# Tensor-engine ordering between the depthwise stage, the next image's grouped convolution and the query stage in a fused convolution and focused-attention kernel

A Trainium2 kernel in raw Bass, reviewed for correctness before it was run.

## The reference

~~~python
import numpy as np
import jax
import jax.numpy as jnp
def _softmax(x, axis=-1):
    return jax.nn.softmax(x, axis=axis)
def _gelu(x):
    return jax.nn.gelu(x, approximate=True)
def _silu(x):
    return jax.nn.silu(x)
def _sigmoid(x):
    return jax.nn.sigmoid(x)
def _layernorm(x, axis=-1, eps=1e-5):
    m = jnp.mean(x, axis=axis, keepdims=True)
    v = jnp.var(x, axis=axis, keepdims=True)
    return (x - m) / jnp.sqrt(v + eps)
def _scatter_add(tgt, idx, src, axis=0):
    return tgt.at[idx].add(src)
def _segment_sum(src, seg, n):
    return jax.ops.segment_sum(src, seg, n)
kernel_name = 'mk_conv_preact_d2_conv_nchw256_23fb9d'
def setup_inputs(seed: int = 0):
    np.random.seed(seed)
    _w = jnp.asarray
    def _rec_inputs():
        import jax
        import jax.numpy as jnp
        _gk = jax.random.key(seed)
        x = -0.0003929 + 0.9999 * jax.random.normal(jax.random.fold_in(_gk, 1), (16, 256, 64, 64), jnp.float32)
        return x
    x = _rec_inputs()
    def _L0_conv_setup():
        import jax, jax.numpy as jnp
        import numpy as np
        import math
        def _rotate_one(kernel, angle):
            kH, kW = (kernel.shape[2], kernel.shape[3])
            cy, cx = ((kH - 1) / 2.0, (kW - 1) / 2.0)
            y = jnp.arange(kH, dtype=kernel.dtype) - cy
            x = jnp.arange(kW, dtype=kernel.dtype) - cx
            yy, xx = jnp.meshgrid(y, x, indexing='ij')
            c, s = (jnp.cos(angle), jnp.sin(angle))
            x_rot = xx * c + yy * s + cx
            y_rot = -xx * s + yy * c + cy
            x0 = jnp.clip(jnp.floor(x_rot), 0, kW - 2)
            y0 = jnp.clip(jnp.floor(y_rot), 0, kH - 2)
            x1 = x0 + 1
            y1 = y0 + 1
            w00 = (x1 - x_rot) * (y1 - y_rot)
            w01 = (x1 - x_rot) * (y_rot - y0)
            w10 = (x_rot - x0) * (y1 - y_rot)
            w11 = (x_rot - x0) * (y_rot - y0)
            x0i = x0.astype(jnp.int32)
            y0i = y0.astype(jnp.int32)
            x1i = x1.astype(jnp.int32)
            y1i = y1.astype(jnp.int32)
            return w00 * kernel[..., y0i, x0i] + w01 * kernel[..., y1i, x0i] + w10 * kernel[..., y0i, x1i] + w11 * kernel[..., y1i, x1i]
        key = jax.random.key(seed)
        ks = jax.random.split(key, 6)
        B, C, H, W = (16, 256, 64, 64)
        G, Cg, K = (8, 32, 3)
        HID = C // 4
        fan_out = Cg * K * K
        return {'x': jax.random.normal(ks[0], (B, C, H, W), jnp.float32), 'base_kernel': jax.random.normal(ks[1], (G, Cg, Cg, K, K), jnp.float32) * np.sqrt(2.0 / fan_out), 'ap_w1': jax.random.normal(ks[2], (HID, C), jnp.float32) * np.sqrt(1.0 / C), 'ap_b1': jnp.zeros((HID,), jnp.float32), 'ap_w2': jax.random.normal(ks[3], (G, HID), jnp.float32) * np.sqrt(1.0 / HID), 'ap_b2': jnp.zeros((G,), jnp.float32), 'meta_w1': jax.random.normal(ks[4], (HID, C), jnp.float32) * np.sqrt(1.0 / C), 'meta_b1': jnp.zeros((HID,), jnp.float32), 'meta_w2': jax.random.normal(ks[5], (C, HID), jnp.float32) * np.sqrt(1.0 / HID), 'meta_b2': jnp.zeros((C,), jnp.float32)}
    _L0_conv_all = _L0_conv_setup()
    _L0_conv_in = {k: v for k, v in _L0_conv_all.items() if k in ('base_kernel', 'ap_w1', 'ap_b1', 'ap_w2', 'ap_b2', 'meta_w1', 'meta_b1', 'meta_w2', 'meta_b2', )}
    del _L0_conv_all
    def _L1_conv_setup():
        import jax, jax.numpy as jnp
        import numpy as np
        from jax import lax
        NUM_HEADS = 8
        FOCUSING_FACTOR = 3.0
        KERNEL_SIZE = 5
        key = jax.random.key(seed)
        ks = jax.random.split(key, 9)
        B, C, H, W = (16, 256, 64, 64)
        s = 0.02
        return {'x': jax.random.normal(ks[0], (B, C, H, W), dtype=jnp.float32), 'Wq': jax.random.normal(ks[1], (C, C), dtype=jnp.float32) * s, 'bq': jax.random.normal(ks[2], (C,), dtype=jnp.float32) * s, 'Wkv': jax.random.normal(ks[3], (2 * C, C), dtype=jnp.float32) * s, 'bkv': jax.random.normal(ks[4], (2 * C,), dtype=jnp.float32) * s, 'Wproj': jax.random.normal(ks[5], (C, C), dtype=jnp.float32) * s, 'bproj': jax.random.normal(ks[6], (C,), dtype=jnp.float32) * s, 'dwc_w': jax.random.normal(ks[7], (C // NUM_HEADS, 1, KERNEL_SIZE, KERNEL_SIZE), dtype=jnp.float32) * s, 'dwc_b': jax.random.normal(ks[8], (C // NUM_HEADS,), dtype=jnp.float32) * s, 'scale_param': jnp.zeros((1, 1, C), dtype=jnp.float32)}
    _L1_conv_all = _L1_conv_setup()
    _L1_conv_in = {k: v for k, v in _L1_conv_all.items() if k in ('Wq', 'bq', 'Wkv', 'bkv', 'Wproj', 'bproj', 'dwc_w', 'dwc_b', 'scale_param', )}
    del _L1_conv_all
    return {
        "x": x,
        "L0_conv_base_kernel": _L0_conv_in["base_kernel"],
        "L0_conv_ap_w1": _L0_conv_in["ap_w1"],
        "L0_conv_ap_b1": _L0_conv_in["ap_b1"],
        "L0_conv_ap_w2": _L0_conv_in["ap_w2"],
        "L0_conv_ap_b2": _L0_conv_in["ap_b2"],
        "L0_conv_meta_w1": _L0_conv_in["meta_w1"],
        "L0_conv_meta_b1": _L0_conv_in["meta_b1"],
        "L0_conv_meta_w2": _L0_conv_in["meta_w2"],
        "L0_conv_meta_b2": _L0_conv_in["meta_b2"],
        "L1_conv_Wq": _L1_conv_in["Wq"],
        "L1_conv_bq": _L1_conv_in["bq"],
        "L1_conv_Wkv": _L1_conv_in["Wkv"],
        "L1_conv_bkv": _L1_conv_in["bkv"],
        "L1_conv_Wproj": _L1_conv_in["Wproj"],
        "L1_conv_bproj": _L1_conv_in["bproj"],
        "L1_conv_dwc_w": _L1_conv_in["dwc_w"],
        "L1_conv_dwc_b": _L1_conv_in["dwc_b"],
        "L1_conv_scale_param": _L1_conv_in["scale_param"],
    }
def reference(x, L0_conv_base_kernel, L0_conv_ap_w1, L0_conv_ap_b1, L0_conv_ap_w2, L0_conv_ap_b2, L0_conv_meta_w1, L0_conv_meta_b1, L0_conv_meta_w2, L0_conv_meta_b2, L1_conv_Wq, L1_conv_bq, L1_conv_Wkv, L1_conv_bkv, L1_conv_Wproj, L1_conv_bproj, L1_conv_dwc_w, L1_conv_dwc_b, L1_conv_scale_param):
    import jax
    import jax.numpy as jnp
    def _L0_conv_ref(x, base_kernel, ap_w1, ap_b1, ap_w2, ap_b2, meta_w1, meta_b1, meta_w2, meta_b2):
        import jax, jax.numpy as jnp
        import numpy as np
        import math
        def _rotate_one(kernel, angle):
            kH, kW = (kernel.shape[2], kernel.shape[3])
            cy, cx = ((kH - 1) / 2.0, (kW - 1) / 2.0)
            y = jnp.arange(kH, dtype=kernel.dtype) - cy
            x = jnp.arange(kW, dtype=kernel.dtype) - cx
            yy, xx = jnp.meshgrid(y, x, indexing='ij')
            c, s = (jnp.cos(angle), jnp.sin(angle))
            x_rot = xx * c + yy * s + cx
            y_rot = -xx * s + yy * c + cy
            x0 = jnp.clip(jnp.floor(x_rot), 0, kW - 2)
            y0 = jnp.clip(jnp.floor(y_rot), 0, kH - 2)
            x1 = x0 + 1
            y1 = y0 + 1
            w00 = (x1 - x_rot) * (y1 - y_rot)
            w01 = (x1 - x_rot) * (y_rot - y0)
            w10 = (x_rot - x0) * (y1 - y_rot)
            w11 = (x_rot - x0) * (y_rot - y0)
            x0i = x0.astype(jnp.int32)
            y0i = y0.astype(jnp.int32)
            x1i = x1.astype(jnp.int32)
            y1i = y1.astype(jnp.int32)
            return w00 * kernel[..., y0i, x0i] + w01 * kernel[..., y1i, x0i] + w10 * kernel[..., y0i, x1i] + w11 * kernel[..., y1i, x1i]
        B, C, H, W = x.shape
        G, Cg = (base_kernel.shape[0], base_kernel.shape[1])
        K = base_kernel.shape[-1]
        pad = (K - 1) // 2
        pooled = x.mean(axis=(2, 3))
        h = jax.nn.relu(pooled @ ap_w1.T + ap_b1)
        angles = jnp.tanh(h @ ap_w2.T + ap_b2) * (math.pi / 4)
        rot = jax.vmap(jax.vmap(_rotate_one), in_axes=(None, 0))(base_kernel, angles)
        w = rot.reshape(B * C, Cg, K, K)
        out = jax.lax.conv_general_dilated(x.reshape(1, B * C, H, W), w, window_strides=(1, 1), padding=[(pad, pad), (pad, pad)], dimension_numbers=('NCHW', 'OIHW', 'NCHW'), feature_group_count=B * G)
        feat = out.reshape(B, C, H, W)
        m = jax.nn.relu(pooled @ meta_w1.T + meta_b1)
        mod = jax.nn.sigmoid(m @ meta_w2.T + meta_b2)
        return feat * mod[:, :, None, None]
    def _L1_conv_ref(x, Wq, bq, Wkv, bkv, Wproj, bproj, dwc_w, dwc_b, scale_param):
        import jax, jax.numpy as jnp
        import numpy as np
        from jax import lax
        NUM_HEADS = 8
        FOCUSING_FACTOR = 3.0
        KERNEL_SIZE = 5
        B, C, H, W = x.shape
        nh = NUM_HEADS
        hd = C // nh
        N = H * W
        num = int(round(N ** 0.5))
        xt = x.reshape(B, C, N).transpose(0, 2, 1)
        q = xt @ Wq.T + bq
        kv = xt @ Wkv.T + bkv
        k, v = (kv[..., :C], kv[..., C:])
        scale = jax.nn.softplus(scale_param)
        q = (jax.nn.relu(q) + 1e-06) / scale
        k = (jax.nn.relu(k) + 1e-06) / scale
        q_norm = jnp.linalg.norm(q, axis=-1, keepdims=True)
        k_norm = jnp.linalg.norm(k, axis=-1, keepdims=True)
        q = q ** FOCUSING_FACTOR
        k = k ** FOCUSING_FACTOR
        q = q / jnp.linalg.norm(q, axis=-1, keepdims=True) * q_norm
        k = k / jnp.linalg.norm(k, axis=-1, keepdims=True) * k_norm
        def split_heads(t):
            return t.reshape(B, N, nh, hd).transpose(0, 2, 1, 3).reshape(B * nh, N, hd)
        q, k, v = (split_heads(q), split_heads(k), split_heads(v))
        z = 1.0 / (jnp.einsum('bic,bc->bi', q, k.sum(axis=1)) + 1e-06)
        kv_state = jnp.einsum('bjc,bjd->bcd', k, v)
        out = jnp.einsum('bic,bcd->bid', q, kv_state) * z[..., None]
        fm = v.transpose(0, 2, 1).reshape(B * nh, hd, num, num)
        fm = lax.conv_general_dilated(fm, dwc_w, window_strides=(1, 1), padding=[(KERNEL_SIZE // 2, KERNEL_SIZE // 2)] * 2, dimension_numbers=('NCHW', 'OIHW', 'NCHW'), feature_group_count=hd) + dwc_b[None, :, None, None]
        fm = fm.reshape(B * nh, hd, N).transpose(0, 2, 1)
        out = out + fm
        out = out.reshape(B, nh, N, hd).transpose(0, 2, 1, 3).reshape(B, N, C)
        out = out @ Wproj.T + bproj
        return out.transpose(0, 2, 1).reshape(B, C, H, W)
    def _gn(v, G=32, eps=1e-5):
        B_, C_, H_, W_ = v.shape
        g = v.reshape(B_, G, C_ // G, H_, W_)
        m = jnp.mean(g, axis=(2, 3, 4), keepdims=True)
        s = jnp.var(g, axis=(2, 3, 4), keepdims=True)
        return ((g - m) / jnp.sqrt(s + eps)).reshape(v.shape)
    def _ln_c(v, eps=1e-6):
        m = jnp.mean(v, axis=1, keepdims=True)
        s = jnp.var(v, axis=1, keepdims=True)
        return (v - m) / jnp.sqrt(s + eps)
    def _ln_t(v, eps=1e-5):
        m = jnp.mean(v, axis=-1, keepdims=True)
        s = jnp.var(v, axis=-1, keepdims=True)
        return (v - m) / jnp.sqrt(s + eps)
    def _to_tokens(v):
        B_, C_, H_, W_ = v.shape
        return v.reshape(B_, C_, H_ * W_).transpose(0, 2, 1)
    def _from_tokens(t, like):
        B_, C_, H_, W_ = like.shape
        return t.transpose(0, 2, 1).reshape(B_, C_, H_, W_)
    x = x + _L0_conv_ref(_gn(x), L0_conv_base_kernel, L0_conv_ap_w1, L0_conv_ap_b1, L0_conv_ap_w2, L0_conv_ap_b2, L0_conv_meta_w1, L0_conv_meta_b1, L0_conv_meta_w2, L0_conv_meta_b2)
    x = x + _L1_conv_ref(_gn(x), L1_conv_Wq, L1_conv_bq, L1_conv_Wkv, L1_conv_bkv, L1_conv_Wproj, L1_conv_bproj, L1_conv_dwc_w, L1_conv_dwc_b, L1_conv_scale_param)
    return x
_drawn_inputs = setup_inputs
def setup_inputs(seed=0):
    import zlib
    import numpy as np
    out = dict(_drawn_inputs(seed))
    spreads = {'L0_conv_ap_b1': (0.0, 0.306),
     'L0_conv_ap_b2': (0.0, 0.267),
     'L0_conv_meta_b1': (0.0, 0.468),
     'L0_conv_meta_b2': (0.0, 0.275),
     'L1_conv_scale_param': (0.0, 0.8)}
    factors = {'L0_conv_ap_w1': 8.0,
     'L0_conv_meta_w1': 8.0,
     'L0_conv_meta_w2': 3.506,
     'L1_conv_Wq': 8.0,
     'L1_conv_bq': 36.529,
     'L1_conv_Wkv': 5.61,
     'L1_conv_bkv': 8.0,
     'L1_conv_Wproj': 4.52,
     'L1_conv_bproj': 3.29,
     'L1_conv_dwc_w': 6.798,
     'L1_conv_dwc_b': 8.0}
    for name, (base, spread) in spreads.items():
        noise = np.random.default_rng([zlib.crc32(name.encode()), seed]).standard_normal(out[name].shape)
        drawn = base * np.exp(spread * noise) if base else spread * noise
        out[name] = jnp.asarray(drawn.astype(out[name].dtype))
    for name, factor in factors.items():
        out[name] = (out[name] * factor).astype(out[name].dtype)
    return out
~~~

## The kernel before

This version failed with a data race:

~~~text
PsumBankConflict: PSUM bank conflict (core 0): PE WRITE(VAB) and the earlier Activation READ(VAB) both use PSUM bank 3, partitions 0-31, and nothing orders them: the earlier instruction is Activation instruction #255 and engine PE is only synchronized with Activation instructions through #254. Two engines may not access one 2048-byte PSUM bank within the same 32-partition quadrant at the same time, reads included and whether or not their bytes overlap (here partitions 0-127 on Activation and 0-127 on PE): the bank is one single-ported RAM per partition and the hardware does not arbitrate. On trn2 the NEFF runs to completion and NRT reports TRAINIUM_NC_ERROR_TYPE_PSUM_COLLISION (NRT_EXEC_COMPLETED_WITH_ERR, code 1004), a colliding read can return corrupted data and a colliding Activation or DVE write is mostly dropped; measured for every pairing of a PE write, an Activation read or write and a DVE read or write in one block, clean across quadrants and across banks. Order the two with a semaphore wait, or put them on different banks. (neuron-cc's scheduler fences such pairs, in a pass concourse does not run; Tile serializes the accesses to each PSUM bank.)
[cut]
~~~

Parts that the change does not touch are left out, as marked.

~~~python
import concourse.bass as bass
from concourse import mybir
from contextlib import ExitStack
def conv_then_focused_attention(
    nc: bass.Bass,
    x: bass.AP,
    conv_w: bass.AP,
    mlp_w1: bass.AP,
    mlp_b1: bass.AP,
    mlp_w2: bass.AP,
    mlp_b2: bass.AP,
    wqkv: bass.AP,
    bqkv: bass.AP,
    head_scale: bass.AP,
    wproj: bass.AP,
    bproj: bass.AP,
    dw_rows: bass.AP,
    dw_taps: bass.AP,
    dw_b: bass.AP,
    out: bass.AP,
):
    f32, f16, bf16 = mybir.dt.float32, mybir.dt.float16, mybir.dt.bfloat16
    ALU = mybir.AluOpType
    ACT = mybir.ActivationFunctionType
    AX = mybir.AxisListType
    RMAX = bass.bass_isa.ReduceOp.max
    B, C, N = x.shape
    P = 128
    HALVES = C // P
    IMG = 64
    UNIT = 512
    NU = N // UNIT
    TPU = UNIT // P
    NT = N // P
    HD = 32
    HEADS = C // HD
    HPH = HEADS // HALVES
    TAPS = 9
    STRIP = 16
    NS = IMG // STRIP
    SROWS, SCOLS = STRIP + 2, IMG + 2
    PROWS = SROWS // 2
    NPARTS = 2 * HALVES * NS
    CHUNKS = 2 * HALVES * NS
    PAIRS = 2 * NU
    XS = 64.0
    GN_EPS = 1e-5
    FOCUS_EPS = 1e-6
    TINY = 1e-30
    KVC = P + HPH
    QUARTER_PI = 0.7853981633974483
    HALF_PI = 1.5707963267948966
    ctx = ExitStack()
    with ctx:
        def sb(name, shape, dt=f32):
            return ctx.enter_context(nc.sbuf_tensor(name, shape, dt))
        def pb(name):
            return ctx.enter_context(nc.psum_tensor(name, [P, 512], f32))
        def sem(name):
            return ctx.enter_context(nc.semaphore(name))
        X = sb("X", [P, HALVES, N])
        XHL = sb("XHL", [P, 2, HALVES, N], f16)
        V = sb("V", [P, HD, 2, NT * HEADS], f16)
        FM = V[:, :, :, :].rearrange("p c a n -> p (c a n)").bitcast(f32).rearrange("p (c n) -> p c n", c=HD)
        TP = sb("TP", [P, HD, 3, 2, P], f16)
        WQ = sb("WQ", [P, 2, HALVES, 3 * C], f16)
        BQ = sb("BQ", [P, 3 * C], f16)
        ONES = sb("ONES", [P, P], f16)
        WP = sb("WP", [P, 2, HALVES, C], f16)
        FL = sb("FL", [P, C])
        BD = sb("BD", [P, 2, HALVES, TAPS, P], f16)
        ZEROS = BD[0:32, 0, 0, 0:2, 32:32 + P // 2 + 1]
        KB = sb("KB", [P, HALVES, TAPS, HD])
        W1 = sb("W1", [P, HALVES, P])
        W2 = sb("W2", [P, C])
        GM = sb("GM", [P, P])
        ID = sb("ID", [P, P])
        KVS = sb("KVS", [P, HALVES, KVC])
        COEF = sb("COEF", [P, TAPS, HALVES * TAPS])
        WK = sb("WK", [P, 3 * 1024])
# ... lines 81 to 83 left out
        SN = 2 * 2 * SROWS * SCOLS // 2
        S = WK[:, 0:SN].bitcast(f16).rearrange("p (g a r c) -> p g a r c", g=2, a=2, r=SROWS)
        VT = sb("VT", [P, 2, 2, HALVES, P + 2])
        QT = VT[:, :, :, :, :].rearrange("p a b c d -> p (a b c d)")[:, 0:1024].rearrange(
            "p (a h n) -> p a h n", a=2, h=HALVES)
        XN = sb("XN", [P, 2, PROWS * IMG])
        ROT = XN[:, 0, :].rearrange("p (h t o) -> p h t o", h=HALVES, t=TAPS)
        RTMP = XN[:, 1, :].rearrange("p (h t o) -> p h t o", h=HALVES, t=TAPS)
        O = sb("O", [P, 2, 2 * C])
        OT = sb("OT", [P, 2, HALVES, UNIT], f16)
        Y = sb("Y", [P, HALVES, UNIT])
        TR = sb("TR", [P, UNIT])
        B1 = sb("B1", [P, 1])
        B2 = sb("B2", [P, 2, HALVES])
        BP = sb("BP", [P, HALVES])
        DWB = sb("DWB", [P, HD])
        CK = sb("CK", [P, 2])
        XX = sb("XX", [P, 2, TAPS])
        ST = sb("ST", [P, HALVES, NU, 6])
        MV = sb("MV", [P, HALVES, 2])
        GS = sb("GS", [P, 8, HALVES])
        MEAN, DEV, SPREAD, VAR, ROOT, STD, RSTD, POOLED = (GS[:, i, :] for i in range(8))
        PR = sb("PR", [P, 9, HALVES])
        SC0, BI0, SC1, BI1, MODA, STDN, CBN, STDC, CBC = (PR[:, i, :] for i in range(9))
        HID = sb("HID", [P, 3])
        ZB = sb("ZB", [P, 4, HALVES])
        SIN = sb("SIN", [P, 3, HALVES])
        TT = sb("TT", [P, 2, HALVES, TAPS])
        TW = sb("TW", [P, 3, 2, HALVES * TAPS])
        S2 = sb("S2", [P, TPU])
        S6 = sb("S6", [P, TPU])
        RATIO = sb("RATIO", [P, 2, TPU])
        NORM = sb("NORM", [P, TPU])
        Z = sb("Z", [P, 2, HEADS])
        SCAL = sb("SCAL", [P, 24])
# ... lines 119 to 123 left out
        F = [pb("F0"), pb("F1")]
        VAB = ctx.enter_context(nc.psum_tensor("VAB", [P, 2, 512], f32))
        VA = [VAB[:, 0, :], VAB[:, 1, :]]
        T = [pb("T0"), pb("T1")]
        PP = pb("PP")
        DW = [F[0], F[1], VA[0], VA[1]]
        SM = pb("SM")
# ... lines 131 to 163 left out
        state_full, state_rdy = sem("state_full"), sem("state_rdy")
        dw_full, fm_rdy = sem("dw_full"), sem("fm_rdy")
        qt_rdy, attn_full, o_rdy = sem("qt_rdy"), sem("attn_full"), sem("o_rdy")
        ot_full, oh_rdy, ol_rdy = sem("ot_full"), sem("oh_rdy"), sem("ol_rdy")
# ... lines 168 to 170 left out
        VLO_CR, FM_CR, O_CR, OL_CR, YA_CR = 2, 4, 2, 2, 2
        Y_CR, AT_CR, OUT_CR, QT_CR = 1, 1, 1, 1
        N_W = 12
        N_CHAIN = 59
        block = ctx.enter_context(nc.Block())
        VF = V[:, :, :, :].rearrange("p c a n -> p (c a n)").bitcast(f32)
# ... lines 177 to 181 left out
        W_A, W_B, W_C, W_D, W_E, W_F = (VF[:, 4096 + 256 * i:4352 + 256 * i] for i in range(6))
# ... lines 183 to 186 left out
        TS = XHL[:, :, :, :].rearrange("p a h n -> p (a h n)").bitcast(f32)[:, 0:CH2 * 3 * P].rearrange(
            "p (c k n) -> p c k n", c=CH2, k=3)
        REVS = CH2 * 3 * P // 512
        REV = XN[:, 1, 0:P]
        TPM = TP[:, :, :, :, :].rearrange("p c k a n -> p (c k) a n")
# ... lines 192 to 200 left out
        def always(d):
            return True
        def carry(eng):
            eng.sem_inc(carried, 1)
        @block.sync
# ... lines 206 to 259 left out
        def _(pool):
# ... lines 261 to 281 left out
            def low(n, dst, hi, src):
                pool.wait_ge(xn_rdy, n + 1)
                pool.wait_ge(h_rdy, n + 1)
                carry(pool)
                g.tensor_tensor(dst, src, hi, ALU.subtract).then_inc(l_rdy, 1)
            def conv_inputs(c, first):
                if not first:
                    pool.wait_ge(cube_used, (c - 1) * 2 * PAIRS + PAIRS + USED_CR)
                    carry(pool)
                for h in range(HALVES):
                    for s in range(NS):
                        i = h * NS + s
                        gi = c * HALVES * NS + i
                        if not first or i >= 2:
                            pool.wait_ge(conv_full, 2 * gi - 2)
                            carry(pool)
                        buf = S[:, i % 2, :, :, :]
                        for e in (0, SCOLS - 1):
# ... lines 300 to 313 left out
            def add_depthwise(b, u, p):
                m = b * PAIRS + 2 * u + p
                pool.wait_ge(z_rdy, 4 * m + 4)
                carry(pool)
                o = O[:, p, :].rearrange("p (t c e) -> p t c e", t=2, c=HD)
                fm = FM[:, :, bass.ds((u * TPU + 2 * p) * HEADS, 2 * HEADS)].rearrange("p c (t e) -> p t c e", t=2)
                g.tensor_tensor(o, o, fm, ALU.add).then_inc(o_rdy, 2)
            def residual(b, u, h):
                pool.wait_ge(y_rdy, (b * NU + u) * HALVES + h + Y_CR)
                carry(pool)
                g.tensor_tensor(TR[:, :], XHL[:, 0, h, bass.ds(u * UNIT, UNIT)],
                                XHL[:, 1, h, bass.ds(u * UNIT, UNIT)], ALU.add).then_inc(tr_rdy, 1)
            def batch(b, last):
                pool.wait_ge(attn_full, b * NT + AT_CR)
                carry(pool)
                g.memset(VT[:, :, :, :, P:P + 1], 1.0).then_inc(ones_rdy, 1)
                if not last:
# ... lines 331 to 339 left out
                residual(b, 0, 0)
                pool.wait_ge(fm_rdy, HD * (b + 1) + FM_CR)
                for u in (1, 2):
                    step(u, True, False)
# ... lines 344 to 355 left out
        def _(dve):
# ... lines 357 to 459 left out
            def means(c, layer):
                dve.wait_ge(stats_rdy, (2 * c + layer + 1) * HALVES * NU)
                carry(dve)
                steps[1] += 1
                v.bn_aggr(MV[:, 0, :], ST[:, 0, :, :].rearrange("p u s -> p (u s)")).then_inc(chain, 1)
# ... lines 465 to 675 left out
            def batch(b, last):
# ... lines 677 to 679 left out
                if not last:
                    dve.wait_ge(x_in, 16 * NU * (b + 2))
                    carry(dve)
                with dve.Fori(1, 5) as u:
                    for p in range(2):
# ... lines 685 to 744 left out
        def _(act):
# ... lines 746 to 750 left out
            act.wait_ge(ready, 1)
            for s, n in ((f_six, SIX_CR), (fm_rdy, FM_CR), (y_act, YA_CR)):
                act.sem_inc(s, n)
            for i in range(2 * REVS):
# ... lines 755 to 830 left out
            def depthwise(b, last):
                for c in range(HD):
                    act.wait_ge(dw_full, b * HD + c + 1)
                    a.activation(FM[:, c, :], DW[c % 4][:, 0:NT * HEADS], ACT.Identity, scale=fm_fac,
                                 bias=DWB[:, c:c + 1]).then_inc(fm_rdy, 1)
                    if not last and c in (24, 25, 26, 27):
                        kernel_block(b + 1, c - 24)
# ... lines 838 to 874 left out
                with act.Fori(1, 5) as u:
                    for p in range(2):
                        step_kv(b, u, p, True)
                for u in range(5, NU):
                    for p in range(2):
                        step_kv(b, u, p, True)
                        if not last and 2 * u + p == 11:
                            root(2 * (b + 1))
                norms(b * 2 * PAIRS + PAIRS - 1, 1, inv_a2)
                if not last:
                    squash(b + 1)
                depthwise(b, last)
                if not last:
                    conv_inputs(b + 1)
                act.wait_ge(kept, b + 1)
                for u in range(2):
                    for p in range(2):
                        step_q(b, u, p, alive(u), False)
                        if not last and 2 * u + p == 1:
                            root(2 * (b + 1) + 1)
                for p in range(2):
                    step_q(b, 2, p, alive(2), False)
                if not last:
                    act.wait_ge(norm_rdy, 2 * (b + 1) + 2)
                with act.Fori(3, NU) as u:
                    for p in range(2):
                        step_q(b, u, p, always, not last)
                for u in range(NU, NU + 3):
                    for p in range(2):
                        step_q(b, u, p, alive(u), not last)
            root(0)
            squash(0)
            for q in range(4):
                kernel_block(0, q)
            first_conv_inputs(0)
            conv_inputs(0)
            root(1)
            act.wait_ge(norm_rdy, 2)
            with act.Fori(0, NU) as u:
                for h in range(HALVES):
                    attn_input(0, u, h)
            with act.Fori(0, B - 1) as b:
                batch(b, False)
            batch(B - 1, True)
        @block.tensor
        def _(pe):
            t_ = nc.tensor
            def group_mean(c, layer):
                pe.wait_ge(mean_rdy, 2 * c + layer + 1)
                t_.matmul(SM[:, 0:2], GM[:, :], DEV, start=True, stop=True).then_inc(mean_mm, 1)
            def group_spread(c, layer):
                pe.wait_ge(spread_rdy, 2 * c + layer + 1)
                t_.matmul(SM[:, 2:4], GM[:, :], SPREAD, start=True, stop=True).then_inc(spread_mm, 1)
            def hidden(c):
                pe.wait_ge(pooled_rdy, c + 1)
                for h in range(HALVES):
                    last = t_.matmul(SM[:, 4:5], W1[:, h, :], POOLED[:, h:h + 1], start=(h == 0), stop=(h == 1))
                last.then_inc(hid_mm, 1)
            def heads(c):
                pe.wait_ge(hid_rdy, 2 * (c + 1))
                for h in range(HALVES):
                    o = 8 + 2 * h
                    last = t_.matmul(SM[:, o:o + 2], W2[:, h * P:(h + 1) * P], HID[:, 0:2], start=True, stop=True)
                last.then_inc(z_mm, 1)
            PASSES = ((0, 0), (0, 1), (1, 0))
            def convolution(c):
                with pe.Fori(0, HALVES) as h:
                    for s in range(NS):
                        i = h * NS + s
                        pe.wait_ge(h_rdy, c * 2 * NPARTS + 2 * i + 2)
                        pe.wait_ge(l_rdy, c * 2 * NPARTS + 2 * i + 2 + L_CR)
                        pe.wait_ge(border, 3 * (c * HALVES * NS + i + 1))
                        for q in range(2):
                            pe.wait_ge(x1_rdy, c * CHUNKS + 2 * i + q + 1)
                            k = 0
                            for wa, xa in PASSES:
                                for t in range(TAPS):
                                    y0 = 8 * q + t // 3
                                    last = t_.matmul(VA[q][:, :], BD[:, wa, bass.ds(h, 1), t, :].rearrange(
                                        "p h o -> p (h o)"), S[:, s % 2, xa, y0:y0 + 8, t % 3:t % 3 + IMG],
                                        start=(k == 0), stop=(k == 3 * TAPS - 1))
                                    k += 1
                            last.then_inc(conv_full, 1)
            def project(b, u, p, banks):
                for bank, c0 in banks:
                    for t in range(2):
                        at = bass.ds(u * UNIT + (2 * p + t) * P, P)
                        o = bank[p][:, t * C:(t + 1) * C]
                        k = 0
                        for h, xa in ((0, 0), (1, 0), (0, 1), (1, 1)):
                            for wa in (0, 1) if xa == 0 else (0,):
                                t_.matmul(o, XHL[:, xa, h, at], WQ[:, wa, h, c0:c0 + C], start=(k == 0), stop=False)
                                k += 1
                        last = t_.matmul(o, ONES[:, :], BQ[:, c0:c0 + C], start=False, stop=True)
                    last.then_inc(f_full if bank is F else v_full, 1)
            def accumulate_state(b, u, p):
                m = b * PAIRS + 2 * u + p
                pe.wait_ge(k_scaled, 2 * (m + 1))
                pe.wait_ge(v_true, m + 1)
                for t in range(2):
                    for h in range(HALVES):
                        last = t_.matmul(T[h][:, 0:P + 1], K3[:, p, t * C + h * P:t * C + (h + 1) * P],
                                         VT[:, p, t, h, 0:P + 1], start=False, stop=False)
                last.then_inc(cube_used, 1)
            def step_kv(b, u, p, started):
                pe.wait_ge(f_max, b * 2 * PAIRS + 2 * u + p + 1)
                pe.wait_ge(v_lo, b * PAIRS + 2 * u + p + 1)
                pe.wait_ge(h_rdy, b * 2 * NPARTS + NPARTS + HALVES * (u + 1))
                pe.wait_ge(l_rdy, b * 2 * NPARTS + NPARTS + HALVES * (u + 1) + L_CR)
                project(b, u, p, ((F, C), (VA, 2 * C)))
                if started:
                    accumulate_state(b, u - 1 + p, 1 - p)
            def depthwise(b):
                for c in range(HD):
                    pe.wait_ge(fm_rdy, b * HD + c + 1)
                    bank = DW[c % 4]
                    k = 0
                    for d in (1, 0, 2):
                        lo, hi = max(0, 1 - d) * HEADS, (NT - max(0, d - 1)) * HEADS
                        for ta, va in PASSES:
                            sh = (d - 1) * HEADS
                            last = t_.matmul(bank[:, lo:hi], TP[:, c, d, ta, :], V[:, c, va, lo + sh:hi + sh],
                                             start=(k == 0), stop=(k == 8))
                            k += 1
                    last.then_inc(dw_full, 1)
            def transpose_q(b, u, p):
                n = b * 2 * PAIRS + PAIRS + 2 * u + p
                pe.wait_ge(f_cube, n + 1 + CUBE_CR)
                pe.wait_ge(qt_rdy, b * PAIRS + 2 * u + p + QT_CR)
                for h in range(HALVES):
                    for t in range(2):
                        last = t_.transpose(T[0][:, (2 * h + t) * P:(2 * h + t + 1) * P],
                                            K3[:, p, t * C + h * P:t * C + (h + 1) * P], ID[:, :])
                last.then_inc(cube_used, 1)
            def attention(b, u, p):
                pe.wait_ge(qt_rdy, b * PAIRS + 2 * u + p + 1 + QT_CR)
                pe.wait_ge(o_rdy, 2 * (b * PAIRS + 2 * u + p) + O_CR)
                for t in range(2):
                    for h in range(HALVES):
                        last = t_.matmul(VA[t][:, h * KVC:(h + 1) * KVC], QT[:, p, h, t * P:(t + 1) * P],
                                         KVS[:, h, :], start=True, stop=True)
                    last.then_inc(attn_full, 1)
            def transpose_o(b, u, p):
                pe.wait_ge(o_rdy, b * NT + u * TPU + 2 * p + 2 + O_CR)
                pe.wait_ge(ol_rdy, b * PAIRS + 2 * u + p + OL_CR)
                for h in range(HALVES):
                    for t in range(2):
                        last = t_.transpose(T[1][:, (2 * h + t) * P:(2 * h + t + 1) * P],
                                            O[:, p, t * C + h * P:t * C + (h + 1) * P], ID[:, :])
                last.then_inc(ot_full, 1)
            def output(b, u, h):
                pe.wait_ge(ol_rdy, b * PAIRS + 2 * (u + 1) + OL_CR)
                pe.wait_ge(y_act, (b * NU + u) * HALVES + h + 1)
                k = 0
                for kk in range(HALVES):
                    for wa, xa in PASSES:
                        last = t_.matmul((PP, SM)[h][:, :], WP[:, wa, kk, h * P:(h + 1) * P], OT[:, xa, kk, :],
                                         start=(k == 0), stop=(k == 5))
                        k += 1
                last.then_inc(y_full, 1)
            def step_q(b, u, p, live):
                if live(p):
                    pe.wait_ge(f_max, b * 2 * PAIRS + PAIRS + 2 * u + p + 1)
                    project(b, u, p, ((F, 0),))
                if live(p - 1):
                    transpose_q(b, u - 1 + p, 1 - p)
                if live(p - 2):
                    attention(b, u - 1, p)
                if p == 1 and live(-4):
                    for h in range(HALVES):
                        output(b, u - 2, h)
                if live(p - 3):
                    transpose_o(b, u - 2 + p, 1 - p)
            def batch(b, last):
                pe.wait_ge(ol_rdy, b * PAIRS + OL_CR)
                pe.wait_ge(qt_rdy, b * PAIRS + QT_CR)
                for h in range(HALVES):
                    t_.matmul(T[h][:, 0:P + 2], ONES[0:32, :], ZEROS, start=True, stop=False)
                step_kv(b, 0, 0, False)
                pe.wait_ge(ones_rdy, b + 1)
                carry(pe)
                step_kv(b, 0, 1, True)
                with pe.Fori(1, 5) as u:
                    for p in range(2):
                        step_kv(b, u, p, True)
                small = {10: lambda: group_mean(b + 1, 0), 11: lambda: group_spread(b + 1, 0),
                         13: lambda: hidden(b + 1), 14: lambda: heads(b + 1)}
                for u in range(5, NU):
                    for p in range(2):
                        step_kv(b, u, p, True)
                        if not last and 2 * u + p in small:
                            small[2 * u + p]()
                accumulate_state(b, NU - 1, 1)
                for h in range(HALVES):
                    fin = t_.matmul(T[h][:, 0:P + 2], ONES[0:32, :], ZEROS, start=False, stop=True)
                fin.then_inc(state_full, 1)
                pe.wait_ge(v_lo, PAIRS * (b + 1) + VLO_CR)
                pe.wait_ge(f_max, b * 2 * PAIRS + PAIRS + MAX_CR)
                carry(pe)
                depthwise(b)
                if not last:
                    pe.wait_ge(bd_lo, 4 * (b + 2))
                    carry(pe)
                    convolution(b + 1)
                    pe.wait_ge(x1_rdy, CHUNKS * (b + 2) + X1_CR)
                pe.wait_ge(fm_rdy, HD * (b + 1) + FM_CR)
                pe.wait_ge(state_rdy, 4 * HPH * (b + 1))
                for u in range(2):
                    for p in range(2):
                        step_q(b, u, p, alive(u))
                        if not last and u == 0:
                            (group_mean, group_spread)[p](b + 1, 1)
                with pe.Fori(2, NU) as u:
                    for p in range(2):
                        step_q(b, u, p, always)
                for u in (NU, NU + 1):
                    for p in range(2):
                        step_q(b, u, p, alive(u))
            pe.wait_ge(ready, 1)
            pe.wait_ge(set_pool, 8)
            tsm = XHL[:, :, :, :].rearrange("p a h n -> p (a h n)").bitcast(f32)
            for i in range(2 * REVS):
                pe.wait_ge(taps_in, 16 * 12 * (i // REVS + 1))
                if i >= 2:
                    pe.wait_ge(tp_dve, i - 1)
                j = i % REVS
                t_.matmul(F[i % 2][:, :], REV, tsm[:, 512 * j:512 * j + 512], start=True, stop=True
                          ).then_inc(rev_full, 1)
            group_mean(0, 0)
            group_spread(0, 0)
            hidden(0)
            heads(0)
            pe.wait_ge(bd_lo, 4)
            convolution(0)
            group_mean(0, 1)
            group_spread(0, 1)
            pe.wait_ge(tp_dve, 2 * REVS)
            with pe.Fori(0, B - 1) as b:
                batch(b, False)
            batch(B - 1, True)
def kernel(x, L0_conv_base_kernel, L0_conv_ap_w1, L0_conv_ap_b1, L0_conv_ap_w2, L0_conv_ap_b2, L0_conv_meta_w1,
           L0_conv_meta_b1, L0_conv_meta_w2, L0_conv_meta_b2, L1_conv_Wq, L1_conv_bq, L1_conv_Wkv, L1_conv_bkv,
           L1_conv_Wproj, L1_conv_bproj, L1_conv_dwc_w, L1_conv_dwc_b, L1_conv_scale_param):
    import numpy as np
    import concourse.bacc as bacc
    from concourse import mybir as mb
    from concourse.bass_utils import run_bass_kernel_spmd
    B, C, H, W = x.shape
    G, HD = L0_conv_base_kernel.shape[0:2]
    order = np.arange(C).reshape(G, HD).T.reshape(-1)
    wkv, bkv = np.asarray(L1_conv_Wkv), np.asarray(L1_conv_bkv)
    taps = np.asarray(L1_conv_dwc_w).reshape(HD, 5, 5)
    arrays = {
        "x": np.asarray(x).reshape(B, C, H * W),
        "conv_w": np.asarray(L0_conv_base_kernel).transpose(0, 2, 3, 4, 1).reshape(C, 9, HD),
        "mlp_w1": np.concatenate([np.asarray(L0_conv_ap_w1), np.asarray(L0_conv_meta_w1)], 0).T,
        "mlp_b1": np.concatenate([np.asarray(L0_conv_ap_b1), np.asarray(L0_conv_meta_b1)]).reshape(-1, 1),
        "mlp_w2": np.concatenate([np.repeat(np.asarray(L0_conv_ap_w2).T, HD, axis=1),
                                  np.asarray(L0_conv_meta_w2).T], 0),
        "mlp_b2": np.concatenate([np.repeat(np.asarray(L0_conv_ap_b2), HD), np.asarray(L0_conv_meta_b2)]
                                 ).reshape(4, C // 2).T,
        "wqkv": np.concatenate([np.asarray(L1_conv_Wq), wkv[:C], wkv[C:][order]], 0).T,
        "bqkv": np.concatenate([np.asarray(L1_conv_bq), bkv[:C], bkv[C:][order]]).reshape(1, -1),
        "head_scale": np.asarray(L1_conv_scale_param).reshape(1, C),
        "wproj": np.asarray(L1_conv_Wproj).T[order],
        "bproj": np.asarray(L1_conv_bproj).reshape(2, C // 2).T,
        "dw_rows": np.pad(taps[:, :, ::-1], ((0, 0), (1, 1), (61, 62))),
        "dw_taps": taps.reshape(1, -1),
        "dw_b": np.asarray(L1_conv_dwc_b).reshape(1, HD),
    }
    arrays = {n: np.ascontiguousarray(v) for n, v in arrays.items()}
    nc = bacc.Bacc("TRN2", target_bir_lowering=False, num_devices=1)
    args = [nc.dram_tensor(n, v.shape, mb.dt.from_np(v.dtype), kind="ExternalInput").ap() for n, v in arrays.items()]
    out = nc.dram_tensor("out", (B, C, H * W), mb.dt.float32, kind="ExternalOutput").ap()
    conv_then_focused_attention(nc, *args, out)
    r = run_bass_kernel_spmd(nc, [arrays], core_ids=[0])
    return r.results[0]["out"].reshape(B, C, H, W)
~~~

## The change

The kernel runs a rotated grouped convolution and focused linear attention over 16 images, overlapping image b's attention with image b+1's convolution. The depthwise stage rotates through four PSUM banks, `DW = [F[0], F[1], VA[0], VA[1]]`, and the convolution then reuses the two `VA` banks. The change makes the tensor engine wait until ScalarE has drained all 32 depthwise results before it starts the next convolution, instead of only before the query stage. A `carry(pe)` follows the wait so that it stands on its own instruction ahead of the later waits.

~~~diff
--- before.py
+++ after.py
@@ -1071,14 +1071,15 @@
                 pe.wait_ge(v_lo, PAIRS * (b + 1) + VLO_CR)
                 pe.wait_ge(f_max, b * 2 * PAIRS + PAIRS + MAX_CR)
                 carry(pe)
                 depthwise(b)
+                pe.wait_ge(fm_rdy, HD * (b + 1) + FM_CR)
+                carry(pe)
                 if not last:
                     pe.wait_ge(bd_lo, 4 * (b + 2))
                     carry(pe)
                     convolution(b + 1)
                     pe.wait_ge(x1_rdy, CHUNKS * (b + 2) + X1_CR)
-                pe.wait_ge(fm_rdy, HD * (b + 1) + FM_CR)
                 pe.wait_ge(state_rdy, 4 * HPH * (b + 1))
                 for u in range(2):
                     for p in range(2):
                         step_q(b, u, p, alive(u))
~~~

## The check

The check is the build for the chip, then a run in the instruction-level simulator with its race detector on. The run must end, and the outputs must be finite and agree with the reference within bounds. The ways it can end:

A. it passes
B. a data race: two accesses to the same memory (SBUF, PSUM or DRAM) that nothing orders, a PSUM bank conflict among them
C. a semaphore race: a wait that different increments can meet, or an increment or clear that is not ordered with a wait and can change what the wait sees
D. deadlock or hang: instructions wait on each other for ever, whether the build finds the cycle, the simulator stops, or the run times out
E. NaN or inf turns up in an output or on the way
F. wrong values: finite, but they differ from the reference by more than the check allows
G. a read of memory that was never written or still holds another tile's data, or an access out of bounds
H. the build refuses the kernel: no space, an operand or instruction that the hardware rules do not allow, or a check of the builder such as low-precision accumulation
I. the chip stops the program with an error

## The review, before the run

**The reported conflict.** Counting pool by pool gives F0 and F1 in banks 0 and 1, and `VAB` in banks 2 and 3. `VA[1]` is therefore `DW[3]`, used by c = 3, 7, ..., 31. In `convolution`, `VA[q]` is written after waits on `h_rdy`, `l_rdy`, `border` and `x1_rdy`. The `x1_rdy` wait covers only earlier convolution chunks. None of the four names the ScalarE read of depthwise c = 31.

The last `fm_rdy` wait inside PE's `depthwise` is `b * HD + 32`. With `FM_CR = 4` that proves 28 reads, c = 0..27. The old full wait stood after `convolution(b + 1)`, so the race was real. The PSUM page of the Trainium skill says software must order such pairs by bank and quadrant, whichever bytes they touch.

**The new wait.** ScalarE seeds `fm_rdy` with 4 and adds one per c, so the value after image b is 4 + 32(b+1).
- The wait `HD * (b + 1) + FM_CR` is exactly that value, on every trip. No smaller set of increments can meet it, and ScalarE is the only visible producer.
- It covers c = 30 and 31 (`VA`) for the convolution, and c = 28 and 29 (F0, F1) for `project` in `step_q`.
- It sits outside `if not last`, so the last image keeps its protection before `attention`.

**Deadlock, the main new risk.** PE now holds the convolution until ScalarE finishes c = 31. ScalarE needs `dw_full` for that, and PE has issued all 32 by then. Between c = 24 and 27 ScalarE also runs `kernel_block`, whose result PE already awaited through `bd_lo`.

Left-out lines may place the first convolution inputs inside this loop. If they waited on `conv_full` of image b+1, there would be a cycle. The old message calls the ScalarE read the earlier access, so if #255 is c = 31, that read came before the PE write to bank 3 and did not need that chunk. VectorE and GpSimd work for the first two strips needs only earlier `conv_full` counts (`2 * gi - 2`).

**Other PSUM banks, checked.**
- Depthwise rotation: c waits for c − 4 through `b * HD + c + 1`. Safe.
- Convolution to attention on `VA`: `x1_rdy, CHUNKS * (b + 2) + X1_CR` stays in place. Safe.
- Attention reuse of `VA`: `o_rdy` at 2m + 2 means pair m − 1 is complete through GpSimd, which itself waits `z_rdy` at 4(m − 1) + 4. Safe if all readers of `VA` count in `z_rdy`.
- T[0] and T[1]: `state_rdy`, then `qt_rdy` and `ol_rdy`, and both again at the next image's start. Safe.
- PP and SM in `output`: `y_act` at n + 1 with two credits means output n − 2 is read. Safe.
- SM shared by `group_mean`, `group_spread`, `hidden`, `heads` and `output`: this relies on VectorE and ScalarE program order in left-out lines. It is plausible, and the new `fm_rdy` wait orders PE after `squash(b + 1)`.

**SBUF.** `FM` overlays `V` channel by channel. `FM[:, c, :]` is written only after `dw_full` for c, when PE has read that channel. `QT` overlays `VT`; GpSimd's memset waits on `attn_full`. `S` overlays `WK`; GpSimd waits on `cube_used`.

**Semaphores.** `carried` gains one increment per image, and no visible code waits on it. The `fm_rdy` expression is unchanged, so no new register form appears.

**Numerics.** No arithmetic, layout or dtype changes. The hi/lo f16 passes are as before.

**Least trusted place.** The stretch from `convolution(b + 1)` through `step_q` inside the image loop deserves the least trust. The earlier run stopped at its start, so its cross-engine orderings are unproven, above all SM reuse and K3 or `S` reuse of `WK`.

Chances: A 0.61, B 0.19, C 0.03, D 0.06, E 0.02, F 0.05, G 0.02, H 0.01, I 0.01.

Forecast: A

## The result

The version passed the check.

## Why

The two versions differ only in where one wait stands and in the `carry(pe)` added after it, so the pair of runs carries most of the explanation.

**The bank-3 conflict.** `DW = [F[0], F[1], VA[0], VA[1]]` and `DW[c % 4]` send c = 31 to `VA[1]`. The earlier tool message names `VAB` and bank 3, an Activation read first and a PE write after it.

PE's last wait inside `depthwise` is `fm_rdy` at b·32 + 32. ScalarE seeds `fm_rdy` with `FM_CR = 4`, so that wait proves only 28 reads of the image, c = 0 to 27. `convolution(b + 1)` then writes `VA[q]`.

The new `pe.wait_ge(fm_rdy, HD * (b + 1) + FM_CR)` asks for 36 at b = 0 and 516 at b = 15. That is the seed plus all 32 increments of every image so far, so c = 31 must have been read. The passing run shows that this removed the reported conflict.

**The last image.** The wait stands outside `if not last`. With B = 16, fifteen trips gain the earlier wait. The last image has no next convolution, so its wait still comes straight after `depthwise(b)` and guards F and VA for `step_q`.

**No deadlock.** In PE's code order `depthwise(b)` comes first and issues all 32 `dw_full` increments; the wait follows. ScalarE's printed loop needs `dw_full` and, at c = 24 to 27, `kernel_block`. `kernel_block` cannot need `convolution(b + 1)` if it feeds `bd_lo`, because PE already waited on `bd_lo` before that convolution. Left-out lines could have added another need; the run ended, so none closed a cycle.

**Neighbouring reuse.** The `x1_rdy` wait at `CHUNKS * (b + 2) + X1_CR` still separates the convolution from the later `VA` writes of `attention`. Inside `depthwise`, the wait for c still proves that c − 4 was read.

**Aliases and numbers.** One channel of V takes 2 × 256 × 2 = 1024 bytes, and one channel of FM takes 256 × 4 = 1024. `FM[:, c, :]` therefore overwrites only channel c, after `dw_full` for c. No arithmetic changed, and the outputs agreed with the reference.

**Slips that would open a gap or hang it (not run).**
- Without `FM_CR` the wait proves 28 reads again, and the `fm_rdy` chain leaves the same gap.
- With `HD * (b + 2) + FM_CR`, PE waits for reads of an image whose depthwise it has not issued, and the kernel hangs.
- Inside `if not last`, the last image loses its direct order between the final depthwise reads and `step_q`.

**Not settled.** The message says PE was synchronised through #254, one short of #255. If #255 is c = 31, something beyond the printed `fm_rdy` waits ordered PE up to #254; the printed lines do not show what. The ordering of the small `SM` matmuls and of `WK` reuse rests partly on left-out lines; only the clean run vouches for them. Whether a narrower wait would have been enough was not run.

## On a chip

No chip run is shown. The PSUM page of the Trainium skill says the hardware does not arbitrate such bank conflicts and reports them by status 1004 with possibly wrong data, so safety there rests on these same semaphore waits, which hold whatever the engine speeds are. The accuracy of the ScalarE activation tables on silicon is left open by the simulator pass.

## The review in hindsight

The review was right. The deciding step was counting the seeded semaphore: "c = 0..27" proved by the last wait in `depthwise`, against "4 + 32(b+1)" for the moved one. It then checked that the wait sat outside `if not last`, and that PE had already issued every depthwise that ScalarE needed.

One real gap remains. It counted four reads beyond the `fm_rdy` chain but did not set that against the message, which says PE was synchronised through #254 with #255 the first uncovered. If #255 is c = 31, the printed `fm_rdy` waits are not the whole ordering. The forecast did not depend on this, because the new wait covers all 32 reads either way.

Its `SM` judgement was "plausible" and leaned on left-out lines, and it said so. It also set 0.19 on a further race, and named as least trusted the stretch at whose start it took the earlier run to have stopped.

## What to carry to other kernels

When a semaphore is seeded with credits, subtract the seed before deciding which reads a wait proves: a producer's last throttling wait usually leaves as many reads uncovered as there are credits. Where PSUM banks rotate through one stage and are reused by the next, put the full-drain wait before the first write of the next stage, not before a later one. When a wait moves earlier, check that everything its producer needs has already been issued, and that the last trip still executes it.
